# A change to a kernel

A Trainium2 kernel in Tile for eight cores. Each change is traced through the code before it is run; then its result is given, and at the end why.

## The inputs

From the reference program:

~~~python
kernel_name = 'mk_adj_preln_d1_adj_r2_ff9b28'
_drawn_inputs = setup_float32
def setup_float32(seed: int=0):
    np.random.seed(seed)
    _w = jnp.asarray
    def _rec_inputs():
        import jax
        import jax.numpy as jnp
        _gk = jax.random.key(0)
        x = -0.0005963 + 1.001 * jax.random.normal(jax.random.fold_in(_gk, 1), (2048, 256), jnp.float32)
        _w = (1.0 + jnp.arange(2048, dtype=jnp.float32)) ** (-0.5)
        _w = _w / _w.mean()
        _pij = jnp.clip(0.0078125 * _w[:, None] * _w[None, :], 0.0, 1.0)
        _a = jax.random.uniform(jax.random.fold_in(_gk, 2), (2048, 2048)) < _pij
        _af = _a.astype(jnp.float32)
        adj = _af
        return (x, adj)
    x, adj = _rec_inputs()
    def _L0_gnn_setup():
        import jax, jax.numpy as jnp
        import numpy as np
        N = 3072
        D_IN = 256
        D_OUT = 256
        DENSITY = 0.005
        key = jax.random.key(0)
        ks = jax.random.split(key, 12)
        x = jax.random.normal(ks[0], (N, D_IN), dtype=jnp.float32)
        adj_a = (jax.random.uniform(ks[1], (N, N)) < DENSITY).astype(jnp.float32)
        adj_b = (jax.random.uniform(ks[2], (N, N)) < DENSITY).astype(jnp.float32)
        W_sa = jax.random.normal(ks[3], (D_IN, D_OUT), dtype=jnp.float32) * (1.414 / np.sqrt(D_IN + D_OUT))
        a_sa = jax.random.normal(ks[4], (1, 2 * D_OUT), dtype=jnp.float32) * (1.414 / np.sqrt(1 + 2 * D_OUT))
        stdv = 1.0 / np.sqrt(D_OUT)
        W_gcnb = jax.random.uniform(ks[5], (D_IN, D_OUT), minval=-stdv, maxval=stdv, dtype=jnp.float32)
        b_gcnb = jax.random.uniform(ks[6], (D_OUT,), minval=-stdv, maxval=stdv, dtype=jnp.float32)
        s = 1.0 / np.sqrt(2 * D_IN)
        Wa = jax.random.uniform(ks[7], (1, 2 * D_IN), minval=-s, maxval=s, dtype=jnp.float32)
        ba = jax.random.uniform(ks[8], (1,), minval=-s, maxval=s, dtype=jnp.float32)
        Wb = jax.random.uniform(ks[9], (1, 2 * D_IN), minval=-s, maxval=s, dtype=jnp.float32)
        bb = jax.random.uniform(ks[10], (1,), minval=-s, maxval=s, dtype=jnp.float32)
        return {'x': x, 'adj_a': adj_a, 'adj_b': adj_b, 'W_sa': W_sa, 'a_sa': a_sa, 'W_gcnb': W_gcnb, 'b_gcnb': b_gcnb, 'Wa': Wa, 'ba': ba, 'Wb': Wb, 'bb': bb}
    _L0_gnn_all = _L0_gnn_setup()
    _L0_gnn_in = {k: v for k, v in _L0_gnn_all.items() if k in ('W_sa', 'a_sa', 'W_gcnb', 'b_gcnb', 'Wa', 'ba', 'Wb', 'bb')}
    del _L0_gnn_all
    return {'x': x, 'adj': adj, 'L0_gnn_W_sa': _L0_gnn_in['W_sa'], 'L0_gnn_a_sa': _L0_gnn_in['a_sa'], 'L0_gnn_W_gcnb': _L0_gnn_in['W_gcnb'], 'L0_gnn_b_gcnb': _L0_gnn_in['b_gcnb'], 'L0_gnn_Wa': _L0_gnn_in['Wa'], 'L0_gnn_ba': _L0_gnn_in['ba'], 'L0_gnn_Wb': _L0_gnn_in['Wb'], 'L0_gnn_bb': _L0_gnn_in['bb']}
def setup_float32(seed=0):
    import zlib
    import numpy as np
    out = dict(_drawn_inputs(seed))
    spreads = {}
    factors = {'L0_gnn_W_sa': 2.942, 'L0_gnn_a_sa': 8.0, 'L0_gnn_b_gcnb': 23.426, 'L0_gnn_Wa': 4.262}
    for name, (base, spread) in spreads.items():
        noise = np.random.default_rng([zlib.crc32(name.encode()), seed]).standard_normal(out[name].shape)
        drawn = base * np.exp(spread * noise) if base else spread * noise
        out[name] = jnp.asarray(drawn.astype(out[name].dtype))
    for name, factor in factors.items():
        out[name] = (out[name] * factor).astype(out[name].dtype)
    return out
def setup_inputs():
    return {k: jnp.asarray(v).astype(jnp.bfloat16) for k, v in setup_float32(0).items()}
~~~

## The kernel

This version passes the check below.

~~~python
from concourse import mybir
from concourse.masks import make_identity
from concourse.libnrt import logical_to_physical_core_id, PhysicalAddress, get_dma_mask_from_physical
F32 = mybir.dt.float32
BF = mybir.dt.bfloat16
F16 = mybir.dt.float16
OP = mybir.AluOpType
ACT = mybir.ActivationFunctionType
C8 = ("core_a", "core_b", "hbm")
def input_shard_spec():
    return {"x": (C8, None), "adj": (C8, None)}
def kernel(tc, ins, outs):
    nc = tc.nc
    x, adj, out = ins["x"], ins["adj"], outs[0]
    W_sa, a_sa, W_g, b_g = ins["L0_gnn_W_sa"], ins["L0_gnn_a_sa"], ins["L0_gnn_W_gcnb"], ins["L0_gnn_b_gcnb"]
    Wa, ba, Wb, bb = ins["L0_gnn_Wa"], ins["L0_gnn_ba"], ins["L0_gnn_Wb"], ins["L0_gnn_bb"]
    D = 256
    ET_ = mybir.EngineType
    with tc.sbuf_pool(name="sb", bufs=1) as p, tc.psum_pool(name="rot", bufs=4) as rp, \
            tc.psum_pool(name="acc", bufs=1) as accp, \
            tc.manual_schedule(engines={ET_.PE, ET_.DVE, ET_.Activation, ET_.Pool, ET_.SP}):
        xs = p.tile([128, 2, D], BF, name="xs")
        rows = p.tile([128, 512], BF, name="rows")
        brow = p.tile([128, D + 2], BF, name="brow")
        ones = p.tile([128, 256], BF, name="ones")
        nc.vector.memset(rows[:], 0.0)
        nc.vector.memset(ones[:], 1.0)
        nc.vector.memset(brow[:], 0.0)
        wsa = p.tile([128, 2, D], BF, name="wsa")
        ad = [p.tile([128, 2, 512], BF, name="ad%d" % k) for k in range(4)]
        wg = p.tile([128, 2, D + 2], BF, name="wg")
        av = adj[:, :].rearrange("(t p) j -> p t j", p=128)
        def load_adj(eng, k):
            eng.dma_start(out=ad[k][:], in_=av[:, :, k * 512:(k + 1) * 512])
        bab = p.tile([128, 2], BF, name="bab")
        nc.sync.dma_start(out=xs[:], in_=x[:, :].rearrange("(t p) d -> p t d", p=128))
        nc.scalar.dma_start(out=wsa[:], in_=W_sa[:, :].rearrange("(k p) d -> p k d", p=128))
        nc.gpsimd.dma_start(out=rows[1:2, :], in_=Wa[:, :])
        nc.gpsimd.dma_start(out=rows[2:3, :], in_=Wb[:, :])
        nc.sync.dma_start(out=wg[:, :, 0:D], in_=W_g[:, :].rearrange("(k p) d -> p k d", p=128))
        nc.scalar.dma_start(out=rows[0:1, :], in_=a_sa[:, :])
        load_adj(nc.sync, 0)
        load_adj(nc.sync, 1)
        nc.sync.dma_start(out=brow[0:1, 0:D], in_=b_g[:].unsqueeze(0))
        load_adj(nc.sync, 2)
        load_adj(nc.sync, 3)
        nc.sync.dma_start(out=bab[:, 0:1], in_=ba[:].unsqueeze(0).to_broadcast([128, 1]))
        nc.sync.dma_start(out=bab[:, 1:2], in_=bb[:].unsqueeze(0).to_broadcast([128, 1]))
        ident = p.tile([128, 128], BF, name="ident")
        make_identity(nc, ident[:])
        lneps = p.tile([128, 1], F32, name="lneps")
        nc.vector.memset(lneps[:], -11.512925464970229)
        sq = p.tile([128, 1], F32, name="sq")
        nc.scalar.activation(sq[:], lneps[:], ACT.Exp)
        ve = p.tile([128, 2], F32, name="ve")
        mhalf = p.tile([128, 2], F32, name="mhalf")
        nc.vector.memset(mhalf[:], -0.5)
        ones16 = p.tile([128, 128], F16, name="ones16")
        nc.vector.memset(ones16[:], 1.0)
        oall = p.tile([128, 2, 8, 256], BF, name="oall")
        gall = [p.tile([128, 8, D + 2], BF, name="gall%d" % t) for t in range(2)]
        wall = [p.tile([128, 8, D + 2], BF, name="wall%d" % t) for t in range(2)]
        srall = p.tile([128, 8, 2], F32, name="srall")
        y = p.tile([128, 2, D], BF, name="y")
        gw = [p.tile([128, D + 2], BF, name="gw%d" % t) for t in range(2)]
        hw = [p.tile([128, D + 2], BF, name="hw%d" % t) for t in range(2)]
        PA = [accp.tile([128, D + 2], F32, name="PA%d" % i) for i in range(2)]
        EH = [accp.tile([128, D + 2], F32, name="EH%d" % i) for i in range(2)]
        def bank(shape, dt, name):
            return rp.tile(shape, dt, name=name, tag="rot")
        def warm(n):
            for _ in range(n):
                nc.tensor.matmul(EH[0][:, 0:256], ones[:, 0:128], ones[:], start=True, stop=True)
        with tc.collective(replica_groups=[list(range(8))], shared_outs=[srall[:], gall[0][:], gall[1][:], wall[0][:], wall[1][:], oall[:]], sems=11) as cc:
            s = cc.sems
            def gather(dst, src, sem):
                inc = cc.remote_dma_broadcast_einops(dst[:], src[:], remote_sem=sem, repeat="R p f -> S p R f")
                cc.wait_inc(sem, inc, acquire=[dst[:]])
            st = p.tile([128, 2, 6], F32, name="st")
            mv = p.tile([128, 2, 2], F32, name="mv")
            rstd = p.tile([128, 2], F32, name="rstd")
            h = [p.tile([128, D], BF, name="h%d" % t) for t in range(2)]
            xh = p.tile([128, 2, D], F32, name="xh")
            for t in range(2):
                nc.vector.bn_stats(st[:, t, :], xs[:, t, :])
            for t in range(2):
                nc.vector.bn_aggr(mv[:, t, :], st[:, t, :])
            nc.gpsimd.tensor_scalar_add(ve[:], mv[:, :, 1], 1e-5)
            nc.gpsimd.tensor_tensor(rstd[:], ve[:], mhalf[:], op=OP.pow)
            nc.gpsimd.tensor_scalar_add(xh[:, 0], xs[:, 0], 0.5)
            for t in range(2):
                nc.vector.tensor_scalar(h[t][:], xs[:, t, :], mv[:, t, 0:1], 0.0, op0=OP.subtract, op1=OP.max)
            warm(10)
            wsaT = p.tile([128, 2, D], BF, name="wsaT")
            pw = bank([128, 2, D], BF, "pw")
            for k in range(2):
                for ko in range(2):
                    nc.tensor.transpose(pw[:, ko, k * 128:(k + 1) * 128], wsa[:, k, ko * 128:(ko + 1) * 128], ident[:])
            nc.scalar.copy(wsaT[:], pw[:])
            pq = EH[1][:, 8:20].rearrange("p (q e) -> p q e", q=4)
            for q in range(4):
                nc.tensor.matmul(pq[:, q, :], rows[:, q * 128:(q + 1) * 128], ident[:, 0:3], start=True, stop=True)
            acol = p.tile([128, 2, 2], BF, name="acol")
            nc.vector.tensor_copy(acol[:], EH[1][:, 8:20].rearrange("p (s k e) -> p s k e", s=2, k=2)[:, :, :, 0])
            adT = p.tile([128, 2, 8, 256], BF, name="adT")
            Q = p.tile([128, 2, 8, 256], BF, name="Q")
            pts = {}
            def adj_t(k, rs=(0, 1)):
                pt = pts[k] if k in pts else bank([128, 2, 2, 256], BF, "pt")
                for r in rs:
                    for t in range(2):
                        for ih in range(2):
                            c = (r * 2 + t) * 128
                            nc.tensor.transpose(pt[:, t, r, ih * 128:(ih + 1) * 128], ad[k][:, ih, c:c + 128], ident[:])
                pts[k] = pt
            def adj_evac(k, on_act):
                sl = adT[:, :, 2 * k:2 * k + 2, :]
                (nc.scalar.copy if on_act else nc.vector.tensor_copy)(sl, pts[k][:])
            def adj_mask(k, n):
                nc.vector.tensor_scalar(Q[:, :, 2 * k:2 * k + 2 * n, :], adT[:, :, 2 * k:2 * k + 2 * n, :], 0.0, None, op0=OP.not_equal)
            hT = p.tile([128, 2, 256], BF, name="hT")
            wc = p.tile([128, 2, 4], BF, name="wc")
            pwl = EH[1][:, 0:4].rearrange("p (k s) -> p k s", k=2)
            prow = EH[0][:, 0:8].rearrange("p (t n) -> p t n", t=2)
            def h_transpose(t):
                ph = bank([128, 2, 128], BF, "ph")
                for k in range(2):
                    nc.tensor.transpose(ph[:, k, :], h[t][:, k * 128:(k + 1) * 128], ident[:])
                return ph
            ph0 = h_transpose(0)
            ph1 = h_transpose(1)
            warm(1)
            nc.vector.tensor_copy(wg[:, :, D:D + 2], pq[:, 0:2, 1:3])
            nc.vector.tensor_copy(wc[:, :, 2:4], pq[:, 2:4, 1:3])
            nc.vector.tensor_copy(hT[:, :, 0:128], ph0[:])
            nc.vector.tensor_copy(hT[:, :, 128:256], ph1[:])
            pgw = []
            def g_part(t):
                t_ = bank([128, D + 2], F32, "pgw%d" % t)
                for k in range(2):
                    nc.tensor.matmul(t_[:], hT[:, k, t * 128:(t + 1) * 128], wg[:, k, :], start=(k == 0), stop=(k == 1))
                nc.scalar.activation(gw[t][:], t_[:], ACT.Copy, scale=rstd[:, t:t + 1])
            for k in range(2):
                for ko in range(2):
                    nc.tensor.matmul(pwl[:, k, :], wsaT[:, ko, k * 128:(k + 1) * 128], acol[:, :, ko], start=(ko == 0), stop=(ko == 1))
            nc.vector.tensor_copy(wc[:, :, 0:2], pwl)
            g_part(0)
            for t in range(2):
                for k in range(2):
                    nc.tensor.matmul(prow[:, t, :], hT[:, k, t * 128:(t + 1) * 128], wc[:, k, :], start=(t == 0 and k == 0), stop=(t == 1 and k == 1))
            sr = p.tile([128, 2], F32, name="sr")
            nc.vector.tensor_tensor(sr[:], prow[:, :, 1], rstd[:], op=OP.mult)
            dg = p.tile([128, 2, 128], F16, name="dg")
            for t in range(2):
                nc.vector.tensor_scalar(dg[:, t, :], ident[:], prow[:, t, 0:1], rstd[:, t:t + 1], op0=OP.mult, op1=OP.mult)
            own = p.tile([128, 2, 4], F32, name="own")
            nc.vector.tensor_tensor(own[:], prow, rstd[:].unsqueeze(2).to_broadcast([128, 2, 4]), op=OP.mult)
            g_part(1)
            for ih in range(2):
                nc.tensor.matmul(PA[ih][:], ones[:, 0:128], brow[:], start=True, stop=False)
            adj_t(0, (0,))
            psl = EH[1][:, 0:256]
            for t in range(2):
                nc.tensor.matmul(psl[:, t * 128:(t + 1) * 128], ones16[:], dg[:, t, :], start=True, stop=True)
            adj_t(0, (1,))
            fb = p.tile([128, 2], BF, name="fb")
            nc.scalar.activation(fb[:], sr[:], ACT.Exp, scale=-0.01)
            eps = p.tile([128, 2], F32, name="eps")
            nc.scalar.activation(eps[:], own[:, :, 0], ACT.Exp, scale=0.01, bias=lneps[:])
            adj_evac(0, True)
            adj_t(1)
            SL = p.tile([128, 256], F16, name="SL")
            nc.vector.tensor_copy(SL[:], psl)
            gather(srall, sr, s[6])
            gather(gall[0], gw[0], s[7])
            gather(gall[1], gw[1], s[8])
            ff = p.tile([128, 2], F32, name="ff")
            nc.gpsimd.tensor_tensor(ff[:], fb[:], rstd[:], op=OP.mult)
            for t in range(2):
                nc.gpsimd.tensor_copy(hw[t][:, D:D + 2], fb[:, t:t + 1].to_broadcast([128, 2]))
            M = p.tile([128, 2, 8, 256], F16, name="M")
            X = p.tile([128, 2, 8, 256], BF, name="X")
            ET = p.tile([128, 2, 8, 256], BF, name="ET")
            def m_part(t, rs):
                for r in rs:
                    nc.vector.tensor_scalar(M[:, t, r, :], SL[:], srall[:, r, t:t + 1], 0.0, op0=OP.add, op1=OP.max)
            def x_part(t, rs, i0=0, i1=256):
                gs = slice(rs[0], rs[-1] + 1)
                nc.scalar.activation(X[:, t, gs, i0:i1], M[:, t, gs, i0:i1], ACT.Exp, scale=-0.99)
            def tt_part(eng, t, rs, ih):
                gs, ii = slice(rs[0], rs[-1] + 1), slice(ih * 128, ih * 128 + 128)
                eng.tensor_tensor(ET[:, t, gs, ii], X[:, t, gs, ii], Q[:, t, gs, ii], op=OP.mult)
            def a_part(t, rs, stop=False):
                for r in rs:
                    for ih in range(2):
                        nc.tensor.matmul(PA[ih][:], adT[:, t, r, ih * 128:(ih + 1) * 128], gall[t][:, r, :],
                                         start=False, stop=(stop and r == rs[-1]))
            def e_part(ih, t, rs, start=False, stop=False):
                for r in rs:
                    nc.tensor.matmul(EH[ih][:], ET[:, t, r, ih * 128:(ih + 1) * 128], wall[t][:, r, :],
                                     start=(start and r == rs[0]), stop=(stop and r == rs[-1]))
                    if start and r == rs[0]:
                        for e in range(2):
                            nc.tensor.matmul(EH[ih][:, D:D + 1], ident[:], eph[:, e, ih:ih + 1], start=False, stop=False)
            G0, G1, GA = range(0, 4), range(4, 8), range(8)
            adj_t(2)
            phw = bank([128, 2, D], F32, "phw")
            for t in range(2):
                for k in range(2):
                    nc.tensor.matmul(phw[:, t, :], hT[:, k, t * 128:(t + 1) * 128], wsa[:, k, :], start=(t == 0 and k == 0), stop=(t == 1 and k == 1))
            adj_t(3)
            adj_evac(2, True)
            m_part(0, G0)
            adj_evac(1, False)
            m_part(0, G1)
            nc.scalar.activation(hw[0][:, 0:D], phw[:, 0, :], ACT.Copy, scale=ff[:, 0:1])
            nc.scalar.activation(hw[1][:, 0:D], phw[:, 1, :], ACT.Copy, scale=ff[:, 1:2])
            x_part(0, GA, 0, 128)
            adj_evac(3, True)
            for t in range(2):
                nc.gpsimd.tensor_tensor(own[:, t, 2:4], own[:, t, 2:4], bab[:], op=OP.add)
            eph = p.tile([128, 2, 2], BF, name="eph")
            nc.gpsimd.tensor_copy(eph[:, 0, :], eps[:])
            nc.gpsimd.tensor_tensor(eph[:, 1, :], eps[:], eph[:, 0, :], op=OP.subtract)
            nc.gpsimd.tensor_scalar_add(xh[:, 1], xs[:, 1], 0.5)
            gather(wall[0], hw[0], s[9])
            gather(wall[1], hw[1], s[10])
            adj_mask(0, 2)
            tt_part(nc.gpsimd, 0, G0, 0)
            m_part(1, G0)
            x_part(1, G0)
            tt_part(nc.gpsimd, 1, G0, 0)
            m_part(1, G1)
            x_part(1, G1, 0, 128)
            adj_mask(2, 1)
            adj_mask(3, 1)
            tt_part(nc.gpsimd, 1, G0, 1)
            tt_part(nc.vector, 0, G1, 0)
            a_part(0, range(6))
            a_part(1, range(6))
            a_part(0, range(6, 8))
            a_part(1, range(6, 8), stop=True)
            e_part(0, 0, G0, start=True)
            gl = p.tile([128, 2, 2], F32, name="gl")
            gt = p.tile([128, 2, 2], F32, name="gt")
            gate = p.tile([128, 2, 2], F32, name="gate")
            z1 = p.tile([128, 2, D], F32, name="z1")
            for ih in range(2):
                nc.vector.tensor_tensor(gl[:, ih, :], PA[ih][:, D:D + 2], own[:, ih, 2:4], op=OP.add)
            nc.scalar.activation(gt[:], gl[:], ACT.Tanh, scale=0.5)
            x_part(0, G0, 128, 256)
            x_part(0, G1, 128, 256)
            x_part(1, G1, 128, 256)
            tt_part(nc.gpsimd, 1, G1, 1)
            tt_part(nc.vector, 1, G1, 0)
            nc.vector.tensor_scalar(gate[:], gt[:], 0.5, 0.5, op0=OP.mult, op1=OP.add)
            gm = p.tile([128, 2, 4], F32, name="gm")
            nc.vector.tensor_scalar_max(gm[:, :, 0], gate[:, :, 0], 1e-20)
            tt_part(nc.vector, 0, G0, 1)
            nc.vector.reciprocal(gm[:, :, 2], gm[:, :, 0])
            nc.vector.tensor_scalar_mul(gm[:, :, 1], gm[:, :, 0], 0.5)
            nc.vector.tensor_tensor(gm[:, :, 3], gate[:, :, 1], gm[:, :, 2], op=OP.mult)
            tt_part(nc.vector, 0, G1, 1)
            for ih in range(2):
                nc.scalar.activation(z1[:, ih, :], PA[ih][:, 0:D], ACT.Copy, scale=gm[:, ih, 3:4])
            e_part(0, 0, G1)
            e_part(0, 1, G0)
            e_part(0, 1, G1, stop=True)
            e_part(1, 0, G0, start=True)
            e_part(1, 0, G1)
            e_part(1, 1, G0)
            e_part(1, 1, G1, stop=True)
            rden = p.tile([128, 2], F32, name="rden")
            z = p.tile([128, 2, D], F32, name="z")
            th = p.tile([128, 2, D], F32, name="th")
            for ih in range(2):
                nc.vector.reciprocal(rden[:, ih:ih + 1], EH[ih][:, D:D + 1])
                for c in (slice(0, 128), slice(128, 256)):
                    nc.vector.scalar_tensor_tensor(z[:, ih, c], EH[ih][:, c], rden[:, ih:ih + 1], z1[:, ih, c], op0=OP.mult, op1=OP.add)
                    nc.scalar.activation(th[:, ih, c], z[:, ih, c], ACT.Tanh, scale=gm[:, ih, 1:2])
                for c in (slice(0, 128), slice(128, 256)):
                    nc.vector.scalar_tensor_tensor(y[:, ih, c], th[:, ih, c], 0.5, xh[:, ih, c], op0=OP.mult, op1=OP.add)
            ov = out[:, :].rearrange("(r t p) d -> p t r d", r=8, t=2)
            pieces = [(0, 0, 64, nc.sync), (0, 64, 128, nc.scalar)] + \
                     [(1, 0, 32, nc.sync), (1, 32, 64, nc.scalar), (1, 64, 96, nc.sync), (1, 96, 128, nc.sync)]
            for arm in tc.SwitchCoreId([ET_.Pool, ET_.SP, ET_.Activation], n=128):
                rank = arm.logical % 8
                phys = [logical_to_physical_core_id(arm.logical - rank + r, arm.node_id_4, trn_type="TRN2") for r in range(8)]
                dst = PhysicalAddress.from_phys(phys[0], node_id=arm.node_id_4)
                for n, (ih, p0, p1, eng) in enumerate(pieces):
                    if rank:
                        cc.remote_dma(oall[p0:p1, ih, rank], y[p0:p1, ih], remote_sem=s[n], pid=dst.pnc, routing_id=dst.rid,
                                      dma_engine_mask=get_dma_mask_from_physical(arm.pa.phys, phys[0]))
                    else:
                        tot = sum(bin(get_dma_mask_from_physical(q, phys[0])).count("1") for q in phys[1:])
                        cc.wait_inc(s[n], tot, acquire=[oall[p0:p1, ih]])
                        eng.dma_start(out=ov[p0:p1, ih, 1:8], in_=oall[p0:p1, ih, 1:8])
            for ih in range(2):
                nc.gpsimd.dma_start(out=ov[:, ih, 0], in_=y[:, ih])
~~~

## The check

Each version is built for the chip and then run in the instruction-level simulator with its race detector on. The run must end, and the outputs must be finite and agree with the reference within bounds. A version can fail by a data race, a semaphore race, a deadlock, NaN or inf, wrong values, a read of memory that it has not written, or a refusal by the build. The simulator fills memory that was never written with NaN and refuses most reads of bytes that still belong to an earlier tile. Tile gives a tile its slot at its first write; tiles of one tag take their slots in the order in which the code first writes them, while other ready work may be reordered; a deadlock over slots is found when the kernel is built.

## Change 1, to the kernel above

~~~diff
--- before.py
+++ after.py
@@ -71,7 +71,7 @@
         def warm(n):
             for _ in range(n):
                 nc.tensor.matmul(EH[0][:, 0:256], ones[:, 0:128], ones[:], start=True, stop=True)
-        with tc.collective(replica_groups=[list(range(8))], shared_outs=[srall[:], gall[0][:], gall[1][:], wall[0][:], wall[1][:], oall[:]], sems=11) as cc:
+        with tc.collective(replica_groups=[list(range(8))], shared_outs=[srall[:], gall[0][:], gall[1][:], wall[0][:], wall[1][:], oall[:]], sems=12) as cc:
             s = cc.sems
             def gather(dst, src, sem):
                 inc = cc.remote_dma_broadcast_einops(dst[:], src[:], remote_sem=sem, repeat="R p f -> S p R f")
@@ -171,9 +171,9 @@
             adj_t(1)
             SL = p.tile([128, 256], F16, name="SL")
             nc.vector.tensor_copy(SL[:], psl)
-            gather(srall, sr, s[6])
-            gather(gall[0], gw[0], s[7])
-            gather(gall[1], gw[1], s[8])
+            gather(srall, sr, s[7])
+            gather(gall[0], gw[0], s[8])
+            gather(gall[1], gw[1], s[9])
             ff = p.tile([128, 2], F32, name="ff")
             nc.gpsimd.tensor_tensor(ff[:], fb[:], rstd[:], op=OP.mult)
             for t in range(2):
@@ -195,13 +195,15 @@
                     for ih in range(2):
                         nc.tensor.matmul(PA[ih][:], adT[:, t, r, ih * 128:(ih + 1) * 128], gall[t][:, r, :],
                                          start=False, stop=(stop and r == rs[-1]))
-            def e_part(ih, t, rs, start=False, stop=False):
+            def e_part(ih, t, rs, parts, start=False, stop=False):
                 for r in rs:
-                    nc.tensor.matmul(EH[ih][:], ET[:, t, r, ih * 128:(ih + 1) * 128], wall[t][:, r, :],
-                                     start=(start and r == rs[0]), stop=(stop and r == rs[-1]))
-                    if start and r == rs[0]:
-                        for e in range(2):
-                            nc.tensor.matmul(EH[ih][:, D:D + 1], ident[:], eph[:, e, ih:ih + 1], start=False, stop=False)
+                    for part in parts:
+                        dst, cols = (EH[ih][:, 0:130], slice(128, D + 2)) if part == 0 else (EB[ih][:], slice(0, 128))
+                        nc.tensor.matmul(dst, ET[:, t, r, ih * 128:(ih + 1) * 128], wall[t][:, r, cols],
+                                         start=(start and r == rs[0]), stop=(stop and r == rs[-1]))
+                        if start and r == rs[0] and part == 0:
+                            for e in range(2):
+                                nc.tensor.matmul(EH[ih][:, 128:129], ident[:], eph[:, e, ih:ih + 1], start=False, stop=False)
             G0, G1, GA = range(0, 4), range(4, 8), range(8)
             adj_t(2)
             phw = bank([128, 2, D], F32, "phw")
@@ -223,8 +225,8 @@
             nc.gpsimd.tensor_copy(eph[:, 0, :], eps[:])
             nc.gpsimd.tensor_tensor(eph[:, 1, :], eps[:], eph[:, 0, :], op=OP.subtract)
             nc.gpsimd.tensor_scalar_add(xh[:, 1], xs[:, 1], 0.5)
-            gather(wall[0], hw[0], s[9])
-            gather(wall[1], hw[1], s[10])
+            gather(wall[0], hw[0], s[10])
+            gather(wall[1], hw[1], s[11])
             adj_mask(0, 2)
             tt_part(nc.gpsimd, 0, G0, 0)
             m_part(1, G0)
@@ -240,7 +242,11 @@
             a_part(1, range(6))
             a_part(0, range(6, 8))
             a_part(1, range(6, 8), stop=True)
-            e_part(0, 0, G0, start=True)
+            EB = [bank([128, 128], F32, "EB%d" % i) for i in range(2)]
+            for ih in range(2):
+                e_part(ih, 0, GA, (0, 1), start=True)
+                e_part(ih, 1, GA, (0,), stop=True)
+                e_part(ih, 1, GA, (1,), stop=True)
             gl = p.tile([128, 2, 2], F32, name="gl")
             gt = p.tile([128, 2, 2], F32, name="gt")
             gate = p.tile([128, 2, 2], F32, name="gate")
@@ -249,40 +255,42 @@
                 nc.vector.tensor_tensor(gl[:, ih, :], PA[ih][:, D:D + 2], own[:, ih, 2:4], op=OP.add)
             nc.scalar.activation(gt[:], gl[:], ACT.Tanh, scale=0.5)
             x_part(0, G0, 128, 256)
+            tt_part(nc.vector, 1, G1, 0)
+            gm = p.tile([128, 2, 4], F32, name="gm")
+            nc.vector.tensor_scalar(gate[:], gt[:], 0.5, 0.5, op0=OP.mult, op1=OP.add)
+            nc.vector.tensor_scalar_max(gm[:, :, 0], gate[:, :, 0], 1e-20)
+            nc.vector.reciprocal(gm[:, :, 2], gm[:, :, 0])
+            nc.vector.tensor_tensor(gm[:, :, 3], gate[:, :, 1], gm[:, :, 2], op=OP.mult)
+            nc.vector.tensor_scalar_mul(gm[:, :, 1], gm[:, :, 0], 0.5)
+            tt_part(nc.vector, 0, G0, 1)
+            nc.scalar.activation(z1[:, 0, :], PA[0][:, 0:D], ACT.Copy, scale=gm[:, 0, 3:4])
             x_part(0, G1, 128, 256)
             x_part(1, G1, 128, 256)
             tt_part(nc.gpsimd, 1, G1, 1)
-            tt_part(nc.vector, 1, G1, 0)
-            nc.vector.tensor_scalar(gate[:], gt[:], 0.5, 0.5, op0=OP.mult, op1=OP.add)
-            gm = p.tile([128, 2, 4], F32, name="gm")
-            nc.vector.tensor_scalar_max(gm[:, :, 0], gate[:, :, 0], 1e-20)
-            tt_part(nc.vector, 0, G0, 1)
-            nc.vector.reciprocal(gm[:, :, 2], gm[:, :, 0])
-            nc.vector.tensor_scalar_mul(gm[:, :, 1], gm[:, :, 0], 0.5)
-            nc.vector.tensor_tensor(gm[:, :, 3], gate[:, :, 1], gm[:, :, 2], op=OP.mult)
-            tt_part(nc.vector, 0, G1, 1)
-            for ih in range(2):
-                nc.scalar.activation(z1[:, ih, :], PA[ih][:, 0:D], ACT.Copy, scale=gm[:, ih, 3:4])
-            e_part(0, 0, G1)
-            e_part(0, 1, G0)
-            e_part(0, 1, G1, stop=True)
-            e_part(1, 0, G0, start=True)
-            e_part(1, 0, G1)
-            e_part(1, 1, G0)
-            e_part(1, 1, G1, stop=True)
+            nc.scalar.activation(z1[:, 1, :], PA[1][:, 0:D], ACT.Copy, scale=gm[:, 1, 3:4])
             rden = p.tile([128, 2], F32, name="rden")
             z = p.tile([128, 2, D], F32, name="z")
             th = p.tile([128, 2, D], F32, name="th")
-            for ih in range(2):
-                nc.vector.reciprocal(rden[:, ih:ih + 1], EH[ih][:, D:D + 1])
-                for c in (slice(0, 128), slice(128, 256)):
-                    nc.vector.scalar_tensor_tensor(z[:, ih, c], EH[ih][:, c], rden[:, ih:ih + 1], z1[:, ih, c], op0=OP.mult, op1=OP.add)
-                    nc.scalar.activation(th[:, ih, c], z[:, ih, c], ACT.Tanh, scale=gm[:, ih, 1:2])
-                for c in (slice(0, 128), slice(128, 256)):
-                    nc.vector.scalar_tensor_tensor(y[:, ih, c], th[:, ih, c], 0.5, xh[:, ih, c], op0=OP.mult, op1=OP.add)
+            halves = (slice(128, 256), slice(0, 128))
+            def z_part(ih, part):
+                c = halves[part]
+                src = EB[ih][:] if part else EH[ih][:, 0:128]
+                nc.vector.scalar_tensor_tensor(z[:, ih, c], src, rden[:, ih:ih + 1], z1[:, ih, c], op0=OP.mult, op1=OP.add)
+                nc.scalar.activation(th[:, ih, c], z[:, ih, c], ACT.Tanh, scale=gm[:, ih, 1:2])
+            def y_part(ih, part):
+                c = halves[part]
+                nc.vector.scalar_tensor_tensor(y[:, ih, c], th[:, ih, c], 0.5, xh[:, ih, c], op0=OP.mult, op1=OP.add)
+            for ih in range(2):
+                nc.vector.reciprocal(rden[:, ih:ih + 1], EH[ih][:, 128:129])
+                z_part(ih, 0)
+                if ih == 0:
+                    tt_part(nc.vector, 0, G1, 1)
+                z_part(ih, 1)
+                y_part(ih, 0)
+                y_part(ih, 1)
             ov = out[:, :].rearrange("(r t p) d -> p t r d", r=8, t=2)
-            pieces = [(0, 0, 64, nc.sync), (0, 64, 128, nc.scalar)] + \
-                     [(1, 0, 32, nc.sync), (1, 32, 64, nc.scalar), (1, 64, 96, nc.sync), (1, 96, 128, nc.sync)]
+            pieces = [(0, 0, 32, nc.sync), (0, 32, 96, nc.scalar), (0, 96, 128, nc.sync),
+                      (1, 0, 32, nc.sync), (1, 32, 64, nc.scalar), (1, 64, 96, nc.sync), (1, 96, 128, nc.scalar)]
             for arm in tc.SwitchCoreId([ET_.Pool, ET_.SP, ET_.Activation], n=128):
                 rank = arm.logical % 8
                 phys = [logical_to_physical_core_id(arm.logical - rank + r, arm.node_id_4, trn_type="TRN2") for r in range(8)]
~~~

### Trace

1. The diff, hunk by hunk.
- `sems=11` becomes `sems=12`.
- The gathers of `srall`, `gall[0]`, `gall[1]` move to `s[7]`, `s[8]`, `s[9]`.
- `e_part` gains `parts`. Part 0 writes `EH[ih][:, 0:130]` from `wall` columns 128:258; part 1 writes `EB[ih]` from columns 0:128. The `eph` matmuls go to `EH` column 128.
- The `wall` gathers move to `s[10]`, `s[11]`.
- `EB`, two tiles of tag "rot", is made, and every `e_part` call now stands right after `a_part`, before `gl`.
- The `tt_part`, `gm` and `z1` lines are reordered; the old `e_part` calls after them go away.
- The tail becomes `z_part` and `y_part`, with `tt_part(nc.vector, 0, G1, 1)` inside it.
- `pieces` has seven entries in place of six.

2. Semaphores. Pieces are n = 0..6, so they use `s[0]`..`s[6]`; the gathers use `s[7]`..`s[11]`. That is 7 + 5 = 12, equal to `sems=12`, with no index used twice. On rank 0, `tot` is formed per piece from the masks of the seven senders, and each sender issues one `remote_dma` per n. The count holds for n = 6 as for n = 0.

3. Pieces cover the rows. For ih 0: 0:32, 32:96, 96:128. For ih 1: four slices of 32. All 128 partitions are covered once in each. `rank` 0 waits with `acquire` on the same slice that its DMA reads, so this part closes.

4. Columns. `wall` is 258 wide; `slice(128, D + 2)` is 130 columns, which matches `EH[ih][:, 0:130]`. The weight `fb` lies in `wall` columns 256 and 257, which land at `EH` columns 128 and 129. `rden` reads `EH[ih][:, 128:129]`, and the `eph` matmuls add to that column. In `z_part`, part 0 takes `halves[0]` = 128:256 from `EH[:, 0:128]`, part 1 takes 0:128 from `EB`. The mapping is right.

5. PSUM groups. Does a start in one group clear another? `EH[ih]` is an own bank, and `EB[ih]` takes a whole bank of "rot". At r = 0 part 0 starts `EH`, then the two `eph` matmuls accumulate, then part 1 starts `EB`. The Trainium skill's PSUM page says that `first_mm` clears only its own 2 KiB bank over the written quadrants, so the interleaving of the two groups is harmless. The last r = 7 of each t = 1 call carries stop.

6. Slots of "rot". `bufs=4`; with PA and EH that makes 8 banks. First writes in the tag come in code order: `pw`, `ph0`, `ph1`, `pgw0`, `pgw1`, the `pt` tiles and `phw`, then `EB0` and `EB1`. Could `EB` wait for ever? The tiles before it are released by `adj_evac(1)`, `adj_evac(2)`, `adj_evac(3)` and the two `hw` activations, all of which precede the `e_part` lines and none of which needs `EB`. No cycle over slots.

7. New operands. `z_part` has one PSUM tensor (`EH` or `EB`), a pointer scalar `rden` in SBUF and `z1` in SBUF. That is one PSUM tensor input, legal for VectorE. `gm` columns 0, 1, 2, 3 are all written before the `z1` and Tanh lines read them.

8. Who writes `ET` before the moved matmuls read it? The `tt_part` calls above the new loop are:
- `tt_part(nc.gpsimd, 0, G0, 0)`: t 0, r 0..3, columns 0:128;
- `tt_part(nc.gpsimd, 1, G0, 0)`: t 1, r 0..3, 0:128;
- `tt_part(nc.gpsimd, 1, G0, 1)`: t 1, r 0..3, 128:256;
- `tt_part(nc.vector, 0, G1, 0)`: t 0, r 4..7, 0:128.

9. First trips. For ih = 0, `e_part(0, 0, GA, (0, 1), start=True)` reads t 0, r 0..7, columns 0:128. All eight slices are written above. Fine.

10. Middle trip. `e_part(0, 1, GA, (0,), stop=True)` reads t 1. For r 0..3 the slice is written. At r = 4 it reads `ET[:, 1, 4, 0:128]`. The only line that writes it is `tt_part(nc.vector, 1, G1, 0)`, now below the `x_part(0, G0, 128, 256)` line, after the whole `e_part` loop in the code. Does anything make the matmul wait for it? Dependencies come from the access history as the code is traced: a read traced before the write gives a write-after-read edge, so the VectorE multiply is made to follow the matmul. The edge points the wrong way.

11. Last trips. For ih = 1, `e_part(1, 0, GA, (0, 1), start=True)` reads t 0, r 0..7, columns 128:256. These come from `tt_part(nc.vector, 0, G0, 1)` and from `tt_part(nc.vector, 0, G1, 1)`, the latter inside the tail after `z_part(0, 0)`. Both are later. `e_part(1, 1, ...)` at r 4..7 needs `tt_part(nc.gpsimd, 1, G1, 1)`, also later. In the old code each of these calls stood below its `tt_part`; that placement is gone.

12. Could `ET` hold something valid there anyway? It is allocated once, `bufs=1`, under its own name, and no memset touches it. The bytes of `ET[:, 1, 4:8, 0:128]` have never been written when PE reaches them. Could the wait form a cycle instead? The PE matmuls need `wall`, the earlier `ET` slices and `EB` slots; none needs a later `tt_part`. The later multiplies wait for PE, PE waits for none of them, so the run goes on and does not hang. The reversed pairs are ordered, so they are not a data race.

13. What follows from the read: unwritten SBUF is NaN in the simulator, so the sum into `EH[0]` would carry NaN to `rden`, `z` and `y`. The read itself comes first and is the cause.

14. Weighing. Semaphores, pieces, columns, banks and slots close. The moved `e_part` loop reads four of the eight (t, G, ih) blocks of `ET` ahead of their only writers, on every schedule that keeps the traced order. The forecast is a read of never-written `ET` bytes, first at t 1, r 4, ih 0; a report as NaN in the output is the nearest alternative wording.

Verdict before the run: it reads memory that it has not written, or goes out of bounds (chance of passing: 3 in 100).

### Result

The version read memory that it had not written, or went out of bounds.

~~~text
concourse.bass_interp.WorkerFailure: Worker process crashed during simulation: 2 (exit code 1), 3 (exit code 1), 4 (exit code 1), 6 (exit code 1), 8 (exit code 1)
Worker 2 raised RuntimeError: Attempt to read data for sbuf tensor ET_282 (id: 55) accessed memory that's uninitialized
(The other workers' errors are in this exception's `raised`, and on stderr.)
~~~

## Trying a fix

Steps 10 and 11 found this. Worker 2's message names `ET_282` (id 55), the tile `ET`, without a slice; those steps give the blocks read before their `tt_part`. Each `e_part` call has to follow its writers, so the ih 1 calls go into the tail.

~~~diff
--- before.py
+++ after.py
@@ -244,8 +244,5 @@
             a_part(1, range(6, 8), stop=True)
             EB = [bank([128, 128], F32, "EB%d" % i) for i in range(2)]
-            for ih in range(2):
-                e_part(ih, 0, GA, (0, 1), start=True)
-                e_part(ih, 1, GA, (0,), stop=True)
-                e_part(ih, 1, GA, (1,), stop=True)
+            e_part(0, 0, GA, (0, 1), start=True)
             gl = p.tile([128, 2, 2], F32, name="gl")
             gt = p.tile([128, 2, 2], F32, name="gt")
@@ -257,4 +254,6 @@
             x_part(0, G0, 128, 256)
             tt_part(nc.vector, 1, G1, 0)
+            e_part(0, 1, GA, (0,), stop=True)
+            e_part(0, 1, GA, (1,), stop=True)
             gm = p.tile([128, 2, 4], F32, name="gm")
             nc.vector.tensor_scalar(gate[:], gt[:], 0.5, 0.5, op0=OP.mult, op1=OP.add)
@@ -286,4 +285,7 @@
                 if ih == 0:
                     tt_part(nc.vector, 0, G1, 1)
+                    e_part(1, 0, GA, (0, 1), start=True)
+                    e_part(1, 1, GA, (0,), stop=True)
+                    e_part(1, 1, GA, (1,), stop=True)
                 z_part(ih, 1)
                 y_part(ih, 0)
~~~

All eight `ET` blocks are now written above the matmuls that read them, and `EH[1]` and `EB[1]` are finished before the second trip of the tail reads them. `EB[1]` is first written later, but still after `EB[0]` and after the last uses of the older "rot" tiles. The remaining risk is a second fault hidden so far, in the twelve semaphores or the seven pieces; their counts and rows close, so a pass is likely. Chance of passing: 91 in 100.

The patched version passed the check.

The pass confirms that the three hunks together clear the refused read and that no second fault shows in the check; the patched version was not run on a chip. The patch cures the fault and adds no more order than the data needs. The column split, the seven pieces and the twelve semaphores stay. Only the single `e_part` loop above `gl` is given up. No hunk was tested alone.

## Why change 1 failed

The rule comes from Tile's tracing: dependencies are built from the access history in code order, so a multiply traced after a matmul that reads its bytes is made to follow that matmul and cannot feed it. Before the change these lines were protected by placement, with each `e_part` call below the `tt_part` calls that write its blocks.

A chip would be harmed too: the matmuls would sum whatever bytes `ET` held before the multiplies wrote them (not run).

The trace in hindsight. The forecast was right. Step 10 decided it, and steps 8 and 11 supply the rest. The result settles the doubt of step 12, since the run reached the read and did not hang, and that of step 14, since the read itself was refused before any NaN in the output. The trace named no second fault, and the pass of the patched version shows none. That pass also bears out steps 2 to 6 on semaphores, rows, columns, groups and slots, as far as the check reaches.

To carry over. When a change moves instructions past others in a traced kernel, list the blocks of each operand that the readers among them, or the readers of what they write, read and check that each block's writer is traced earlier, because a later writer gets a write-after-read edge instead of feeding the read.
